# A change to a kernel

A Trainium2 kernel in raw Bass. Each change is traced through the code before it is run; then its result is given, and at the end why.

## The inputs

From the reference program:

~~~python
kernel_name = 'mk_lm_tower_d1_tok_ids768_r4_78b94b'
~~~

The reference program's inputs, by name, type and shape:

~~~text
x: int32 [16, 128]
mask_BS_i1_0: int32 [16, 128]
L0_tok_word_emb: float32 [50257, 192]
L0_tok_pos_emb: float32 [512, 192]
L0_tok_type_emb: float32 [2, 192]
L0_tok_ln_gamma: float32 [192]
L0_tok_ln_beta: float32 [192]
L0_attn_w_qkv: float32 [576, 192]
L0_attn_w_proj: float32 [192, 192]
L0_attn_b_proj: float32 [192]
L0_ffn_Wsc: float32 [192, 4]
L0_ffn_bsc: float32 [4]
L0_ffn_W1c: float32 [4, 192, 768]
L0_ffn_b1c: float32 [4, 768]
L0_ffn_W2c: float32 [4, 768, 192]
L0_ffn_b2c: float32 [4, 192]
L0_ffn_Wsu: float32 [192, 4]
L0_ffn_bsu: float32 [4]
L0_ffn_W1u: float32 [4, 192, 768]
L0_ffn_b1u: float32 [4, 768]
L0_ffn_W2u: float32 [4, 768, 192]
L0_ffn_b2u: float32 [4, 192]
~~~

## The kernel

This version passes the check below. Parts that the changes do not touch are left out, as marked.

~~~python
from contextlib import ExitStack
import concourse.bass as bass
from concourse import mybir
F32 = mybir.dt.float32
F16 = mybir.dt.float16
BF16 = mybir.dt.bfloat16
I32 = mybir.dt.int32
ALU = mybir.AluOpType
ACT = mybir.ActivationFunctionType
AX = mybir.AxisListType.X
ds = bass.ds
P = 128
SEQS = 16
NT = SEQS
N = NT * P
D = 192
D2 = D - P
DX = 2 * P
HEADS = 12
HD = D // HEADS
# ... lines 21 to 26 stand in the diff
CAP = N // E
LAG = 6
TC = NT + E - 1
# ... lines 30 to 35 stand in the diff
SCORE = HD ** -0.5
WE = 2 * F + FC * D
W1 = 3 * F
# ... lines 39 to 44 left out
def upto(engine, semaphore, count):
    if not isinstance(count, int) or count > 0:
        engine.wait_ge(semaphore, count)
def clip(count, most):
    return min(count, most) if isinstance(count, int) else count
def within(i, n):
    return not isinstance(i, int) or 0 <= i < n
def build(nc, ids, types, word, pos, type_emb, gamma, beta, wqkvp, b_proj,
          wr, wexp, b1, b2, xrows, out):
    with ExitStack() as ctx:
        def sb(name, shape, dt):
            return ctx.enter_context(nc.sbuf_tensor(name, shape, dt))
        def sem(name):
            return ctx.enter_context(nc.semaphore(name))
        ident = sb("ident", [P, P], F32)
        before = sb("before", [P, P], F16)
# ... lines 61 to 67 stand in the diff
        token1 = sb("token1", [P, NT], F32)
        iota_m = sb("iota_m", [P, STEPS], F32)
        ranked = sb("ranked", [P, E], F32)
# ... lines 71 to 76 left out
        gamma_sb = sb("gamma_sb", [P, D], F32)
        beta_sb = sb("beta_sb", [P, D], F32)
        bproj_sb = sb("bproj_sb", [P, D], F32)
# ... lines 80 to 86 stand in the diff
        w_tmp = sb("w_tmp", [P, AC], F16)
        stage = sb("stage", [P, 4096], F32)
        w1_f = sb("w1_f", [P, 2, 2 * F], F32)
# ... lines 90 to 100 left out
        rstd = sb("rstd", [P, 2, 3], F32)
        xn = sb("xn", [P, 2, DX], F32)
        att = sb("att", [P, DX], F32)
# ... lines 104 to 110 stand in the diff
        negmax = sb("negmax", [P, RG, CH], F32)
        probs = sb("probs", [P, RG, CH, P], F32)
        probs_t = sb("probs_t", [P, RG, CH, P], F32)
        rden = sb("rden", [P, HEADS, 1], F32)
# ... lines 115 to 133 left out
        scale = sb("scale", [P, R2], F32)
# ... lines 135 to 161 left out
        scale_c = scale[:, :].rearrange("p (i r) -> p i r", r=2)[:, :, 0]
        st = stage
        bias_f = st[:, 2 * AC:2 * AC + 2 * D].rearrange("p (a d) -> p a d", a=2)
        bias_m = st[:, 2 * AC + 2 * D:2 * AC + 4 * D].rearrange("p (a d) -> p a d", a=2)
# ... lines 166 to 177 left out
        bank = ctx.enter_context(nc.psum_tensor("bank", [P, 8, 512], F32))
        V_BANK, X2_BANK, T_BANK, Q_BANK = 4, 5, 6, 7
# ... lines 180 to 188 left out
        s_dconst = sem("s_dconst")
# ... lines 190 to 193 left out
        s_ve, s_rs = sem("s_ve"), sem("s_rs")
        s_hg, s_h, s_bias, s_xn = sem("s_hg"), sem("s_h"), sem("s_bias"), sem("s_xn")
        s_T, s_Thi, s_Tlo = sem("s_T"), sem("s_Thi"), sem("s_Tlo")
# ... lines 197 to 203 stand in the diff
        s_PTe = [sem(f"s_PTe{r}") for r in range(RG)]
        s_OT, s_OB = sem("s_OT"), sem("s_OB")
        s_O, s_rd, s_att = sem("s_O"), sem("s_rd"), sem("s_att")
        s_xn2 = sem("s_xn2")
# ... lines 208 to 228 left out
        def lookup(engine, found, first, n):
            got = nc.values_load_multi_w_load_instructions(
                experts[0:1, ds(first, n)], engines=[engine], min_val=0, max_val=2 * E - 1,
                skip_runtime_bounds_check_because="a count of E - 1 comparisons, plus 0 or E")[1]
# ... lines 233 to 236 left out
        def _(sp):
            sp.dma_start(ids_sb[:, :], ids).then_inc(s_ids, 16)
            sp.dma_start(pos_sb[:, :], pos).then_inc(s_emb, 16)
            sp.dma_start(wide(ty[:, :, :]), type_emb.broadcast_to([P, 2 * D])).then_inc(s_emb, 16)
            sp.dma_start(types_sb[:, :], types).then_inc(s_emb, 16)
            sp.dma_start(gamma_sb[:, :], gamma.broadcast_to([P, D])).then_inc(s_small, 16)
            sp.dma_start(beta_sb[:, :], beta.broadcast_to([P, D])).then_inc(s_small, 16)
            sp.wait_ge(s_word[0], 16)
            sp.dma_start(st[:, 0:AC], wqkvp[0]).then_inc(s_wqkv, 16)
            sp.dma_start(st[:, AC:2 * AC], wqkvp[1]).then_inc(s_wqkv, 16)
            sp.dma_start(bproj_sb[:, :], b_proj.broadcast_to([P, D])).then_inc(s_bproj, 16)
# ... lines 248 to 257 left out
            def body(i):
# ... lines 259 to 268 left out
                if within(n, NT):
                    sp.wait_ge(s_xn2, n + 1)
# ... lines 271 to 274 left out
            sp.dma_start(wide(b2_sb[:, :, :]), b2.broadcast_to([P, 2 * E * D])).then_inc(s_b2, 16)
# ... lines 276 to 278 left out
        def _(pool):
# ... lines 280 to 291 left out
            pool.iota(low_heads_i[:, :], pattern=[[0, 1]], base=0, channel_multiplier=1).then_inc(s_const, 1)
            def word_rows(n):
                pool.indirect_dma_start(
                    out=h[:, n, :], out_offset=None, in_=word,
                    in_offset=bass.IndirectOffsetOnAxis(ap=ids_sb[:, n:n + 1], axis=0)).then_inc(s_word[n % 4], 16)
            def embedding(n):
                pool.wait_ge(s_word[n % 4], 16 * (n // 4 + 1))
                pool.tensor_tensor(h[:, n, :], h[:, n, :], pos_sb[:, :], ALU.add).then_inc(s_add, 1)
            def roots(n):
                upto(pool, s_mv[0], clip(n + 1, NT))
                upto(pool, s_mv[1], clip(n, NT))
                upto(pool, s_mv[2], n - LAG + 1)
                pool.tensor_scalar(vare[:, :], mv[:, n % 2, :, 1], EPS, None, ALU.add).then_inc(s_ve, 1)
                upto(pool, s_h, clip(n - 1, NT))
                pool.wait_ge(s_ve, n + 1)
                pool.tensor_tensor(rstd[:, n % 2, :], vare[:, :], minus_half[:, :], ALU.pow).then_inc(s_rs, 1)
            def first_norm(n):
                pool.wait_ge(s_rs, n + 2)
                upto(pool, s_T, n - 1)
                at = (n + 1) % 2
                for lo, to in ((0, 0), (P, D)):
                    pool.tensor_scalar(xn[:, n % 2, to:to + D - lo], h[:, n, lo:], mv[:, at, 1, 0:1], rstd[:, at, 1:2],
                                       ALU.subtract, ALU.mult).then_inc(s_xn, 1)
            def second_norm(n):
                pool.wait_ge(s_rs, n + LAG + 1)
                upto(pool, s_X2, n - 1)
                upto(pool, s_x, 32 * (n - 1))
                at = (n + LAG) % 2
                pool.tensor_scalar(xn2[:, n % 2, 0:D], h2[:, n % 2, :], mv[:, at, 2, 0:1], rstd[:, at, 2:3],
                                   ALU.subtract, ALU.mult).then_inc(s_xn2, 1)
            pool.wait_ge(s_ids, 16)
            word_rows(0)
            word_rows(1)
            word_rows(2)
            pool.wait_ge(s_pt, 2)
            pool.wait_ge(s_zero, 3)
            embedding(0)
            embedding(1)
            roots(0)
            embedding(2)
            roots(1)
            word_rows(3)
            roots(2)
            first_norm(1)
# ... lines 336 to 360 stand in the diff
                               scale_c.unsqueeze(2).broadcast_to([P, NT, TC]), ALU.mult).then_inc(s_pperm, 1)
            pool.wait_ge(s_x, 32 * NT)
            pool.wait_ge(s_out0, 16 * NT)
            def gather(g):
# ... lines 365 to 367 left out
                pool.indirect_dma_start(
                    out=xg[:, g % GB, :], out_offset=None, in_=xrows,
                    in_offset=bass.IndirectOffsetOnAxis(ap=idx_in[:, g:g + 1], axis=0)).then_inc(s_gather[g % GB], 16)
            def scatter(o):
# ... lines 372 to 377 left out
                pool.indirect_dma_start(
                    out=out, out_offset=bass.IndirectOffsetOnAxis(ap=idx_out[:, o:o + 1], axis=0),
                    in_=y[:, o % YB, :], in_offset=None, bounds_check=N - 1, oob_is_err=False,
                    compute_op=ALU.add).then_inc(s_scatter[o % YB], 16)
# ... lines 382 to 391 left out
        def _(act_e):
            act_e.wait_ge(s_wqkv, 32)
            act_e.wait_ge(s_const, 5)
            act_e.activation(w_hi[:, :], st[:, 0:AC], ACT.Copy, scale=XS).then_inc(s_whi, 1)
# ... lines 396 to 402 stand in the diff
                if n % 2 == 0:
                    act_e.activation(e_w[:, x, 0:F], w1_f[:, x % 2, 0:F], ACT.Copy, scale=XS).then_inc(s_ehi, 1)
                else:
                    upto(act_e, s_esplit, n - 1)
                    act_e.activation(masked[:, :], w1_f[:, x % 2, F:2 * F], ACT.Copy,
                                     scale=low_rows[:, :]).then_inc(s_ehi, 1)
# ... lines 409 to 416 stand in the diff
                    upto(act_e, s_PT[r], n)
                    for c in range(CH):
                        ins = act_e.activation(probs[:, r, c, :], bank[:, r, c * P:(c + 1) * P], ACT.Exp,
                                               bias=negmax[:, r, c:c + 1], scale=1.0)
                    ins.then_inc(s_P[r], 1)
            def turned(n, r):
                if within(n, NT):
                    act_e.wait_ge(s_PT[r], n + 1)
                    upto(act_e, s_O, n)
                    act_e.activation(probs_t[:, r, :, :].rearrange("p c k -> p (c k)"),
                                     bank[:, r, 0:QC], ACT.Copy).then_inc(s_PTe[r], 1)
            def rows_hi(n):
                if within(n, NT + 3):
                    act_e.wait_ge(s_T, n + 1)
                    upto(act_e, s_VY, n)
                    lo, hi = (0 if within(n, NT) else DX), (2 * DX if within(n - 3, NT) else DX)
                    act_e.activation(t_hi[:, lo:hi], bank[:, T_BANK, lo:hi], ACT.Copy, scale=XS).then_inc(s_Thi, 1)
            def second_rows(n):
                if within(n, NT):
                    act_e.wait_ge(s_X2, n + 1)
                    upto(act_e, s_VY, n + 5)
                    act_e.activation(x2t[:, :, :].rearrange("p a t -> p (a t)"), bank[:, X2_BANK, 0:DX],
                                     ACT.Copy).then_inc(s_x2t, 1)
            def attended(n):
                if within(n, NT):
                    act_e.wait_ge(s_O, n + 1)
                    upto(act_e, s_OB, n)
                    act_e.activation(o_t[:, :], bank[:, Q_BANK, 0:QC], ACT.Copy).then_inc(s_OT, 1)
            def halves_hi(i):
                if i in at_step:
# ... lines 447 to 463 stand in the diff
            act_e.activation(ex[:, :, :], lg[:, :, :], ACT.Exp).then_inc(s_ex, 1)
            act_e.activation(warm[:, :], ident[0:1, 0:1], ACT.Gelu).then_inc(s_warm, 1)
            act_e.wait_ge(s_warm, 2)
            def expert_hi(t):
                act_e.wait_ge(s_XT, t + 1)
                upto(act_e, s_H[1], t - 1)
                act_e.activation(xg_hi[:, t % 2, :], bank[:, 4, 0:DX], ACT.Copy,
                                 scale=XS).then_inc(s_xhi, 1)
# ... lines 472 to 475 left out
            for t in range(TT):
# ... lines 477 to 485 left out
                for half in range(2):
                    act_e.wait_ge(s_H[half], t + 1)
                    for f in range(half * 3, half * 3 + 3):
                        ins = act_e.activation(
                            act[:, par, f * P:(f + 1) * P],
                            bank[:, 2 * par + half, (f % 3) * P:(f % 3 + 1) * P],
                            ACT.Gelu, bias=b1_sb[:, ds(found[t], 1), f:f + 1].rearrange("p a b -> p (a b)"),
                            scale=UN)
                    ins.then_inc(s_g[half], 1)
        @block.vector
        def _(dve):
            stt = dve.scalar_tensor_tensor
            dve.wait_ge(s_const, 5)
            dve.tensor_scalar(low_heads_i[:, :], low_heads_i[:, :], HD, None, ALU.bitwise_and).then_inc(s_r, 1)
# ... lines 500 to 506 stand in the diff
            dve.wait_ge(s_emb, 16 * 3)
            dve.tensor_tensor(pos_sb[:, :], pos_sb[:, :], ty[:, 0, :], ALU.add).then_inc(s_pt, 1)
# ... lines 509 to 513 left out
            def projection_bias(part):
                if part == 0:
                    dve.wait_ge(s_bproj, 16)
                    dve.memset(row_xs[:, :], XS).then_inc(s_bias, 1)
                    dve.tensor_scalar(bias_f[:, 0, :], bproj_sb[:, :], VS / UN / XS, None, ALU.mult).then_inc(s_bias, 1)
# ... lines 519 to 524 left out
            def projection_bias_1():
                dve.wait_ge(s_bias, 3)
                dve.tensor_tensor(bias_f[:, 1, :], bias_f[:, 0, :], bias_h[:, 0, :], ALU.subtract).then_inc(s_bias, 1)
                dve.tensor_scalar(bias_m[:, 0, :], bias_h[:, 0, :], ident[:, 0:1], None, ALU.mult).then_inc(s_bias, 1)
                dve.wait_ge(s_bias, 5)
                dve.tensor_copy(bias_h[:, 1, :], bias_f[:, 1, :]).then_inc(s_bias, 1)
            def projection_bias_2():
                dve.wait_ge(s_bias, 6)
                stt(out=bias_m[:, 1, :], in0=bias_h[:, 1, :], scalar=ident[:, 1:2], in1=bias_m[:, 0, :], op0=ALU.mult,
                    op1=ALU.add).then_inc(s_bias, 1)
                dve.tensor_tensor(bias_f[:, 1, :], bias_f[:, 1, :], bias_h[:, 1, :], ALU.subtract).then_inc(s_bias, 1)
                dve.wait_ge(s_bias, 8)
                stt(out=bias_rows[:, :], in0=bias_f[:, 1, :], scalar=ident[:, 2:3], in1=bias_m[:, 1, :], op0=ALU.mult,
                    op1=ALU.add).then_inc(s_bias, 1)
            def split_lo(a, b):
                dve.wait_ge(s_whi, 1)
                stt(out=w_lo[:, a:b], in0=st[:, a:b], scalar=XS, in1=w_hi[:, a:b], op0=ALU.mult,
                    op1=ALU.subtract).then_inc(s_wsplit, 1)
            def split_mix(a, b):
                dve.wait_ge(s_whi, 2)
                stt(out=w_mix[:, a:b], in0=st[:, AC + a:AC + b], scalar=XS, in1=w_tmp[:, a:b], op0=ALU.mult,
                    op1=ALU.subtract).then_inc(s_wsplit, 1)
# ... lines 547 to 550 left out
            def bn_aggr(m, n, at, used, count):
                if within(n, NT):
                    upto(dve, used, count)
                    dve.wait_ge(s_st[m], n + 1)
                    dve.bn_aggr(out=mv[:, at, m, :], in_=stats[:, m, :]).then_inc(s_mv[m], 1)
            def piece_lo(n):
# ... lines 557 to 559 left out
                stt(out=e_w[:, x, F + n % 2 * F:2 * F + n % 2 * F], in0=w1_f[:, x % 2, n % 2 * F:(n % 2 + 1) * F],
                    scalar=XS, in1=high, op0=ALU.mult, op1=ALU.subtract).then_inc(s_esplit, 1)
            def maxima(n, r):
                if within(n, NT):
                    dve.wait_ge(s_S[r // 2], n + 1)
                    upto(dve, s_P[r], n)
                    dve.tensor_reduce(negmax[:, r, :], bank[:, r, 0:QC].rearrange("p (c k) -> p c k", c=CH),
                                      AX, ALU.max, negate=True).then_inc(s_max[r], 1)
            def type_rows(n):
                if within(n, NT):
                    dve.wait_ge(s_add, n + 1)
                    stt(out=h[:, n, :], in0=ty[:, 1, :], scalar=types_f[:, n:n + 1], in1=h[:, n, :], op0=ALU.mult,
                        op1=ALU.add).then_inc(s_e, 1)
            def scaled(n):
                if within(n, NT):
                    if n == 0:
                        dve.wait_ge(s_small, 16 * 2)
                    dve.wait_ge(s_mv[0], n + 1)
                    stt(out=h[:, n, :], in0=h[:, n, :], scalar=mv[:, n % 2, 0, 0:1], in1=gamma_sb[:, :],
                        op0=ALU.subtract, op1=ALU.mult).then_inc(s_hg, 1)
            def embedded(n):
                if within(n, NT):
                    dve.wait_ge(s_rs, n + 1)
                    dve.wait_ge(s_hg, n + 1)
                    stt(out=h[:, n, :], in0=h[:, n, :], scalar=rstd[:, n % 2, 0:1], in1=beta_sb[:, :],
                        op0=ALU.mult, op1=ALU.add).then_inc(s_h, 1)
            def rows_lo(n):
                if within(n, NT + 3):
                    dve.wait_ge(s_Thi, n + 1)
                    lo, hi = (0 if within(n, NT) else DX), (2 * DX if within(n - 3, NT) else DX)
                    stt(out=t_lo[:, lo:hi], in0=bank[:, T_BANK, lo:hi], scalar=XS, in1=t_hi[:, lo:hi],
                        op0=ALU.mult, op1=ALU.subtract).then_inc(s_Tlo, 1)
# ... lines 592 to 599 stand in the diff
                    upto(dve, s_O, n - 1)
                    dve.tensor_scalar(v_sb[:, n % 2, :, 0:HD],
                                      bank[:, V_BANK, 0:D].rearrange("p (h e) -> p h e", h=HEADS),
                                      UN * VS, None, ALU.mult).then_inc(s_v, 1)
            def normalised(n):
                if within(n, NT):
                    dve.wait_ge(s_OB, n + 1)
                    o = bank[:, X2_BANK, 0:QC].rearrange("p (h e) -> p h e", h=HEADS)
                    dve.reciprocal(rden[:, :, :], o[:, :, HD:HD + 1]).then_inc(s_rd, 1)
                    dve.wait_ge(s_rd, n + 1)
                    upto(dve, s_T, n + 3)
                    for h0, at in ((0, 0), (P // HD, D)):
                        g = HEADS - h0
                        dve.tensor_tensor(att[:, at:at + g * HD].rearrange("p (h e) -> p h e", h=g),
                                          o[:, h0:HEADS, 0:HD], rden[:, h0:HEADS, :].broadcast_to([P, g, HD]),
                                          ALU.mult).then_inc(s_att, 1)
            def residual(n):
                if within(n, NT):
                    dve.wait_ge(s_VY, n + 4)
                    upto(dve, s_out0, 16 * (n - 1))
                    upto(dve, s_xn2, n - 1)
                    stt(out=h2[:, n % 2, :], in0=bank[:, V_BANK, D:2 * D], scalar=UN / VS,
                        in1=h[:, n, :], op0=ALU.mult, op1=ALU.add).then_inc(s_h2, 1)
            def logits_out(n):
                if within(n, NT):
                    dve.wait_ge(s_VY, n + 6)
                    dve.tensor_copy(wide(logits[:, ds(n, 1), :]),
                                    bank[:, V_BANK, QC:QC + 2 * E]).then_inc(s_lg, 1)
            def halves_lo(i):
                if i in at_step:
# ... lines 630 to 636 stand in the diff
            def stats_of_e(n):
                bn_stats(0, h[:, n % NT, :], s_e, n)
            def stats_of_h(n):
# ... lines 640 to 642 left out
            def first_rows():
                dve.wait_ge(s_rs, 2)
                for lo, to in ((0, 0), (P, D)):
# ... lines 646 to 679 stand in the diff
            count = [1]
            def own(*written):
                for ins in written:
# ... lines 683 to 686 left out
            spread = lambda t, n: t.unsqueeze(2).broadcast_to([P, n, E])
            in_order = lambda t, n: t.unsqueeze(1).broadcast_to([P, n, E])
            common = pmax[:, :].rearrange("p (i r) -> p i r", r=2)[:, :, 0]
            oh_r = oh[:, :, :].rearrange("p (i r) e -> p i r e", r=2)
            scale_r = scale[:, :].rearrange("p (i r) -> p i r", r=2)
# ... lines 692 to 701 left out
            own(stt(out=chosen[:, :, :], in0=lg[:, :, :], scalar=0.0, in1=in_order(ranked[:, :], R2),
                    op0=ALU.is_ge, op1=ALU.mult))
# ... lines 704 to 707 left out
            own(dve.tensor_reduce(den[:, :], ex[:, :, :], AX, ALU.add),
# ... lines 709 to 711 left out
            def probabilities_2():
                own(dve.tensor_tensor(pmax[:, :], ex_max[:, :], rec[:, :], ALU.mult))
            def probabilities_3():
                own(dve.reciprocal(pm_rec[:, :], pmax[:, :]))
            def probabilities_4():
                own(dve.tensor_tensor(scale[:, :], pmax[:, :], pm_rec[:, :], ALU.mult))
            def route_in():
                dve.wait_ge(s_rank, 1)
                own(stt(out=late[:, 0, :, :], in0=bank[:, 7, 0:NT * E].rearrange("p (i e) -> p i e", e=E),
                        scalar=float(CAP), in1=rkx[:, 0:NT, :], op0=ALU.is_ge, op1=ALU.mult),
                    dve.tensor_tensor(late[:, 1, :, :], under[:, :, :], oh_r[:, :, 0, :], ALU.mult))
                own(dve.tensor_tensor(late[:, 2, :, :], late[:, 0, :, :], late[:, 1, :, :], ALU.add))
                own(dve.tensor_reduce(dropped[:, :], late[:, 2, :, :], AX, ALU.add))
                dve.tensor_tensor(ohx[:, 0:NT, :], oh_r[:, :, 1, :], spread(dropped[:, :], NT),
                                  ALU.mult).then_inc(s_ohx, 1)
            def route_kept():
                dve.wait_ge(s_ohx, 2)
                own(dve.tensor_reduce(valid[:, :], ohx[:, 0:NT, :], AX, ALU.add))
                own(dve.tensor_tensor(tokv[:, :], token1[:, :], valid[:, :], ALU.mult),
                    dve.tensor_tensor(scv[:, :], scale_r[:, :, 1], valid[:, :], ALU.mult))
            pre = bank[:, 7, 0:NT * E].rearrange("p (i e) -> p i e", e=E)
            def route_ranks(u):
                dve.wait_ge(s_pre, u + 1)
                own(dve.tensor_tensor(pos3[:, :, :], pre, ohx[:, 0:NT, :], ALU.mult),
                    dve.tensor_tensor(held[:, :, :], bank[:, 7, NT * E:(NT + 1) * E].unsqueeze(2).broadcast_to([P, E, NT]),
                                      iota_r[:, :].unsqueeze(1).broadcast_to([P, E, NT]), ALU.is_gt))
                with nc.allow_low_precision(reason="sums of one whole number and zeros"):
                    own(dve.tensor_reduce(ends[:, 0, E:], held[:, :, :], AX, ALU.add),
                        dve.tensor_reduce(slot_i[:, 0, :], pos3[:, :, :], AX, ALU.add))
                own(dve.tensor_tensor(ends[:, 1, E:], ends[:, 0, E:], ends[:, 0, E - 1:2 * E - 1], ALU.add),
                    dve.tensor_scalar(slot_lo[:, :], slot_i[:, 0, :], P - 1, None, ALU.bitwise_and))
            def route_tiles(u):
                own(dve.tensor_tensor(ends[:, 2, E:], ends[:, 1, E:], ends[:, 1, E - 2:2 * E - 2], ALU.add),
# ... lines 745 to 811 left out
            def ranks_in():
# ... lines 813 to 818 left out
                dve.tensor_tensor(rkx[:, 0:NT, :], same[:, :, :], oh_r[:, :, 0, :], ALU.mult).then_inc(s_rkx, 1)
# ... lines 820 to 822 left out
            def rows_lo(t):
                dve.wait_ge(s_xhi, t + 1)
                stt(out=xg_lo[:, t % 2, :], in0=bank[:, 4, 0:DX], scalar=XS,
                    in1=xg_hi[:, t % 2, :], op0=ALU.mult, op1=ALU.subtract).then_inc(s_xlo, 1)
            def rows_out(o):
# ... lines 828 to 831 left out
                dve.tensor_tensor(yb[:, :], bank[:, 5, 0:D], wide(b2_sb[:, ds(found[o], 1), :]), ALU.add).then_inc(s_yb, 1)
# ... lines 833 to 835 left out
                dve.tensor_scalar(y[:, o % YB, :], yb[:, :], slot_scale[:, o:o + 1], None, ALU.mult).then_inc(s_y, 1)
# ... lines 837 to 841 left out
            own(dve.tensor_tensor(keys[:, :, :], oh_r[:, :, 0, :], spread(common, NT), ALU.mult))
            rows_lo(0)
            for t in range(TT + 2):
# ... lines 845 to 849 left out
                if t + 1 < TT:
                    rows_lo(t + 1)
# ... lines 852 to 873 left out
        def _(pe):
            pe.wait_ge(s_const, 5)
            def transposed(b, at, rows):
                pe.transpose(bank[:, b, at:at + P], rows[:, 0:P], ident[:, :])
                return pe.transpose(bank[:, b, at + P:at + DX], rows[:, P:DX], ident[:, :])
# ... lines 879 to 882 left out
            def parts(col, n):
                return w_hi[:, col:col + n], w_lo[:, col:col + n], w_mix[:, col:col + n]
            x0h, x1h = t_hi[:, 0:P], t_hi[:, P:DX]
# ... lines 886 to 907 stand in the diff
                ins.then_inc(done, 1)
            def turn(n, r):
                if within(n, NT):
                    pe.wait_ge(s_P[r], n + 1)
                    for c in range(CH):
                        ins = pe.transpose(bank[:, r, c * P:(c + 1) * P], probs[:, r, c, :], ident[:, :])
                    ins.then_inc(s_PT[r], 1)
# ... lines 915 to 921 stand in the diff
                        ins = transposed(T_BANK, 0, xn[:, n % 2, :])
                        if not first or n < 3:
                            ins.then_inc(s_T, 1)
# ... lines 925 to 931 stand in the diff
                    if not first or n + 3 >= NT:
                        ins.then_inc(s_T, 1)
            def second_t(n):
                if within(n, NT):
                    pe.wait_ge(s_xn2, n + 1)
                    upto(pe, s_x2t, n)
                    pe.wait_ge(s_att, 2 * clip(n + 3, NT))
                    ins = transposed(X2_BANK, 0, xn2[:, n % 2, :])
                    ins.then_inc(s_X2, 1)
            def weighted(n):
                if within(n, NT):
                    for r in range(RG):
                        pe.wait_ge(s_PTe[r], n + 1)
                    pe.wait_ge(s_v, n + 2)
                    pe.wait_ge(s_q, clip(n + 2, NT))
                    upto(pe, s_OT, n)
# ... lines 948 to 954 stand in the diff
                if within(n, NT):
# ... lines 956 to 962 stand in the diff
                    heads_of(0, Q_BANK, s_Q)
            def turned_back(n):
                if within(n, NT):
                    pe.wait_ge(s_OT, n + 1)
                    upto(pe, s_x2t, n - 2)
                    for c in range(CH):
                        ins = pe.transpose(bank[:, X2_BANK, c * P:(c + 1) * P], o_t[:, c * P:(c + 1) * P], ident[:, :])
                    ins.then_inc(s_OB, 1)
            def values_of(m):
                if within(m, NT + 5):
                    upto(pe, s_v, clip(m, NT) + 1)
                    upto(pe, s_h2, clip(m - 3, NT))
                    upto(pe, s_lg, m - 5)
# ... lines 976 to 989 stand in the diff
                            pe.matmul(to, lhs, rhs, start=False, stop=False)
                        ins = pe.matmul(to, a1l, mix, start=False, stop=True)
                    if within(m - 5, NT):
                        if m == 5:
                            pe.wait_ge(s_biases, 16 * 2)
                        pe.wait_ge(s_x2t, m - 4)
                        at = bank[:, V_BANK, QC:QC + 2 * E]
                        pe.matmul(at, x2t[:, 0, :], wr_sb[:, 0, :], start=True, stop=False)
# ... lines 998 to 1016 stand in the diff
                pe.matmul(at, before[:, :], of[:, :, :].rearrange("p i e -> p (i e)"), start=True, stop=False)
                for n in range(NT):
                    pe.matmul(bank[:, 7, (n + 1) * E:(NT + 1) * E], ones[:, :],
                              of[:, n:n + 1, :].broadcast_to([P, NT - n, E]), start=False, stop=False,
                              skip_group_check=True)
                ins = pe.matmul(at, ones[:, :], of[:, NT:, :].broadcast_to([P, NT + 1, E]), start=False, stop=True)
# ... lines 1023 to 1046 left out
            for t in range(TT + 1):
# ... lines 1048 to 1067 left out
                if t < TT:
# ... lines 1069 to 1072 left out
                    for half in range(2):
                        upto(pe, s_g[half], t - 1)
                        for f in range(3 * half, 3 * half + 3):
                            hi, lo, mix = (w1[:, par, n * F + f * P:n * F + (f + 1) * P] for n in range(3))
                            ins = five(bank[:, 2 * par + half, (f % 3) * P:(f % 3 + 1) * P],
                                       ((hi, x0h), (lo, x0h), (hi, x0l), (mix, x1h), (mix, x1l)))
                        ins.then_inc(s_H[half], 1)
# ... lines 1080 to 1089 left out
_ORDER = ["ids", "types", "word", "pos", "type_emb", "gamma", "beta", "wqkvp", "b_proj", "wr", "wexp", "b1", "b2"]
def kernel(**inputs):
    import numpy as np
# ... lines 1093 to 1095 left out
    a = {k: np.asarray(v) for k, v in inputs.items()}
    laid = {}
    laid["ids"] = a["x"].T
    laid["types"] = a["mask_BS_i1_0"].T
    laid["word"] = a["L0_tok_word_emb"]
    laid["pos"] = a["L0_tok_pos_emb"][:P]
    laid["type_emb"] = a["L0_tok_type_emb"].reshape(1, 2 * D)
    laid["gamma"] = a["L0_tok_ln_gamma"][None]
    laid["beta"] = a["L0_tok_ln_beta"][None]
    laid["b_proj"] = a["L0_attn_b_proj"][None]
# ... lines 1106 to 1114 stand in the diff
    w1 = np.concatenate([a["L0_ffn_W1c"], a["L0_ffn_W1u"]])
    w2 = np.concatenate([a["L0_ffn_W2c"], a["L0_ffn_W2u"]])
    laid["wexp"] = np.concatenate([
        np.concatenate([*halves(w1[e]), w2[e].reshape(FC, P, D).transpose(1, 0, 2).reshape(P, FC * D)], axis=1)
        for e in range(2 * E)], axis=1)
    laid["b1"] = np.concatenate([a["L0_ffn_b1c"], a["L0_ffn_b1u"]]).reshape(2 * E, FC, P).transpose(2, 0, 1)
    laid["b2"] = np.concatenate([a["L0_ffn_b2c"], a["L0_ffn_b2u"]]).reshape(1, 2 * E * D)
    nc = bacc.Bacc("TRN2", target_bir_lowering=False, num_devices=1)
    arrays, args = {}, []
    for name in _ORDER:
        arrays[f"in_{name}"] = np.ascontiguousarray(laid[name])
        args.append(nc.dram_tensor(f"in_{name}", laid[name].shape, mb.dt.from_np(laid[name].dtype),
# ... lines 1127 to 1131 left out
    return got.reshape(SEQS, P, D)
~~~

## The check

Each version is built for the chip and then run in the instruction-level simulator with its race detector on. The run must end, and the outputs must be finite and agree with the reference within bounds. A version can fail by a data race, a semaphore race, a deadlock, NaN or inf, wrong values, a read of memory that it has not written, or a refusal by the build. The simulator fills memory that was never written with NaN and refuses most reads of bytes that still belong to an earlier tile.

## Change 1, to the kernel above

~~~diff
--- before.py
+++ after.py
@@ -21,6 +21,7 @@
 RG = 4
 CH = HEADS // RG
 QC = CH * P
+QW = 2 * P
 F = 768
 FC = F // P
 E = 4
@@ -30,6 +31,7 @@
 TU = (N - CAP) // P + E - 1
 TT = TC + TU
 EPS = 1e-5
+HEAD = (0, 2, 4, 6, 1, 3, 5, 7, 8, 10, 9, 11)
 XS = 2.0 ** 11
 VS = 2.0 ** -3
 UN = 1.0 / (XS * XS)
@@ -61,7 +63,7 @@
         ones = sb("ones", [P, P], F16)
         low_rows = sb("low_rows", [P, 1], F32)
         low_heads_i = sb("low_heads_i", [P, 1], I32)
-        low_heads = sb("low_heads", [P, 1], F32)
+        masks = sb("masks", [P, CH], F32)
         minus_half = sb("minus_half", [P, 3], F32)
         iota_s = sb("iota_s", [P, P], F32)
         iota_t = sb("iota_t", [P, TC], F32)
@@ -80,7 +82,7 @@
         wr_sb = sb("wr_sb", [P, 2, 2 * E], F32)
         b1_sb = sb("b1_sb", [P, 2 * E, FC], F32)
         b2_sb = sb("b2_sb", [P, 2 * E, D], F32)
-        AC = 2 * QC + D + D
+        AC = 2 * QW + D + D
         w_hi = sb("w_hi", [P, AC], F16)
         w_lo = sb("w_lo", [P, AC], F16)
         w_mix = sb("w_mix", [P, AC], F16)
@@ -104,7 +106,7 @@
         t_hi = sb("t_hi", [P, 2 * DX], F16)
         t_lo = sb("t_lo", [P, 2 * DX], F16)
         warm = sb("warm", [1, 1], F32)
-        q_sb = sb("q_sb", [P, 2, QC], F32)
+        q_sb = sb("q_sb", [P, 2, QW], F32)
         k_sb = sb("k_sb", [P, 2, QC], F32)
         v_sb = sb("v_sb", [P, 2, HEADS, 2 * HD], F32)
         o_t = sb("o_t", [P, QC], F32)
@@ -197,7 +199,7 @@
         s_Q, s_K, s_VY = sem("s_Q"), sem("s_K"), sem("s_VY")
         s_q, s_k = sem("s_q"), sem("s_k")
         s_v, s_h2 = sem("s_v"), sem("s_h2")
-        s_S = [sem(f"s_S{r}") for r in range(RG)]
+        s_S = [sem(f"s_S{half}") for half in range(2)]
         s_max = [sem(f"s_max{r}") for r in range(RG)]
         s_P = [sem(f"s_P{r}") for r in range(RG)]
         s_PT = [sem(f"s_PT{r}") for r in range(RG)]
@@ -336,25 +338,25 @@
             embedding(3)
             word_rows(4)
             word_rows(5)
-            embedding(4)
+            word_rows(6)
             for table, pattern, base, each in ((iota_s, [[1, P]], 0, 0), (iota_t, [[1, TC]], 0, 0),
                                                (token1, [[P, NT]], 1, 1), (iota_m, [[1, STEPS]], 1, 0),
                                                (ranked, [[-1, E]], E, 0), (iota_r, [[P, NT]], 0, 0)):
                 pool.iota(table[:, :], pattern=pattern, base=base, channel_multiplier=each,
                           allow_small_or_imprecise_dtypes=True).then_inc(s_const, 1)
             def body(i):
-                if i < -1:
+                if i < -2:
                     return
-                if within(i + 4, NT + LAG):
-                    roots(i + 4)
-                if within(i + 3, NT):
-                    first_norm(i + 3)
-                if 3 <= i + 7 < NT:
-                    word_rows(i + 7)
-                if within(i - 2, NT):
-                    second_norm(i - 2)
                 if within(i + 6, NT):
                     embedding(i + 6)
+                if within(i + 5, NT + LAG):
+                    roots(i + 5)
+                if within(i + 4, NT):
+                    first_norm(i + 4)
+                if 6 <= i + 9 < NT:
+                    word_rows(i + 9)
+                if within(i - 1, NT):
+                    second_norm(i - 1)
             each_step(body)
             pool.wait_ge(s_pperm_in, 1)
             pool.tensor_tensor(oh_m[:, :, 1, 0:TC], oh_t[:, :, 0:TC],
@@ -396,7 +398,6 @@
             act_e.activation(w_tmp[:, :], st[:, AC:2 * AC], ACT.Copy, scale=low_rows[:, :]).then_inc(s_whi, 1)
             act_e.activation(warm[:, :], ident[0:1, 0:1], ACT.Exp).then_inc(s_warm, 1)
             act_e.wait_ge(s_warm, 1)
-            act_e.wait_ge(s_dconst, 1)
             def piece_hi(n):
                 x = n // 2
                 act_e.wait_ge(s_exp[x % 2], 16 * (x // 2 + 1))
@@ -409,8 +410,8 @@
             def queries(n):
                 if within(n, NT):
                     act_e.wait_ge(s_Q, n + 1)
-                    act_e.activation(q_sb[:, n % 2, :], bank[:, Q_BANK, 0:QC], ACT.Copy,
-                                     scale=low_heads[:, :]).then_inc(s_q, 1)
+                    act_e.activation(q_sb[:, n % 2, :], bank[:, Q_BANK, 0:QW], ACT.Copy,
+                                     scale=UN * SCORE).then_inc(s_q, 1)
             def exps(n, r):
                 if within(n, NT):
                     act_e.wait_ge(s_max[r], n + 1)
@@ -447,17 +448,17 @@
                     piece_hi(at_step[i])
             def body(i):
                 exps(i - 1, 0)
-                attended(i - 2)
-                exps(i - 1, 1)
+                halves_hi(i)
                 exps(i - 1, 3)
                 exps(i - 1, 2)
-                queries(i)
                 turned(i - 1, 1)
                 turned(i - 1, 0)
+                queries(i)
+                turned(i - 1, 3)
                 turned(i - 1, 2)
-                turned(i - 1, 3)
-                halves_hi(i)
                 rows_hi(i + 1)
+                exps(i, 1)
+                attended(i - 1)
                 second_rows(i - 4)
             each_step(body)
             act_e.wait_ge(s_shifted, 1)
@@ -500,7 +501,13 @@
             dve.wait_ge(s_r, 1)
             dve.memset(v_sb[:, :, :, HD:], 1.0).then_inc(s_v, 1)
             dve.wait_ge(s_v, 1)
-            dve.tensor_scalar(low_heads[:, :], low_heads_i[:, :], UN * SCORE / HD, None, ALU.mult).then_inc(s_dconst, 1)
+            dve.tensor_scalar(masks[:, 1:2], low_heads_i[:, :], UN / HD, None, ALU.mult).then_inc(s_dconst, 1)
+            dve.tensor_scalar(masks[:, 0:1], low_heads_i[:, :], -UN / HD, UN, ALU.mult, ALU.add).then_inc(s_dconst, 1)
+            dve.wait_ge(s_dconst, 2)
+            for c in range(2):
+                rows = slice(c * (P // 2), (c + 1) * (P // 2))
+                dve.tensor_copy(masks[rows, 2:3], masks[rows, c:c + 1]).then_inc(s_dconst, 1)
+            dve.wait_ge(s_dconst, 4)
             dve.memset(mv[:, :, :, :].rearrange("p a m c -> p (a m c)"), 1.0).then_inc(s_zero, 1)
             for n in range(2):
                 dve.memset(xn2[:, n, D:DX], 1.0).then_inc(s_zero, 1)
@@ -592,8 +599,12 @@
             def keys_out(n):
                 if within(n, NT):
                     dve.wait_ge(s_K, n + 1)
-                    upto(dve, s_S[RG - 1], n - 1)
-                    dve.tensor_scalar(k_sb[:, n % 2, :], bank[:, T_BANK, 0:QC], UN, None, ALU.mult).then_inc(s_k, 1)
+                    upto(dve, s_S[1], n - 1)
+                    dve.tensor_tensor(k_sb[:, n % 2, 0:QW].rearrange("p (c k) -> p c k", c=2),
+                                      bank[:, T_BANK, 0:P].unsqueeze(1).broadcast_to([P, 2, P]),
+                                      masks[:, 0:2].unsqueeze(2).broadcast_to([P, 2, P]), ALU.mult).then_inc(s_k, 1)
+                    dve.tensor_scalar(k_sb[:, n % 2, QW:], bank[:, T_BANK, P:QW], masks[:, 2:3], None,
+                                      ALU.mult).then_inc(s_k, 1)
             def values_out(n):
                 if within(n, NT):
                     dve.wait_ge(s_VY, n + 1)
@@ -630,7 +641,7 @@
                     piece_lo(at_step[i])
             def maxima(n, r):
                 if within(n, NT):
-                    dve.wait_ge(s_S[r], n + 1)
+                    dve.wait_ge(s_S[r // 2], n + 1)
                     upto(dve, s_P[r], n)
                     dve.tensor_reduce(negmax[:, r, :], bank[:, r, 0:QC].rearrange("p (c k) -> p c k", c=CH),
                                       AX, ALU.max, negate=True).then_inc(s_max[r], 1)
@@ -646,34 +657,34 @@
                     dve.tensor_scalar(xn[:, 0, to:to + D - lo], h[:, 0, lo:], mv[:, 1, 1, 0:1], rstd[:, 1, 1:2],
                                       ALU.subtract, ALU.mult).then_inc(s_xn, 1)
             def body(i):
+                stats_of_e(i + 3)
+                bn_aggr(0, i + 3, (i + 3) % 2, s_rs, i + 3 - 1)
+                bn_aggr(2, i - 3, (i - 3 + LAG) % 2, s_xn2, i - 3 - 1)
+                logits_out(i - 5)
+                bn_aggr(1, i + 2, (i + 2 + 1) % 2, s_xn, 2 * (i + 2 - 1))
+                if i == -1:
+                    split_lo(0, 2 * QW)
+                    split_mix(0, 2 * QW)
+                maxima(i, 1)
+                rows_lo(i + 1)
+                if i == -1:
+                    split_lo(2 * QW, AC)
+                    split_mix(2 * QW, AC)
+                maxima(i, 0)
+                values_out(i)
+                maxima(i, 3)
+                maxima(i, 2)
+                type_rows(i + 4)
+                keys_out(i + 1)
+                scaled(i + 3)
                 if i == -2:
                     first_rows()
-                bn_aggr(2, i - 3, (i - 3 + LAG) % 2, s_xn2, i - 3 - 1)
-                maxima(i, 3)
-                logits_out(i - 5)
-                maxima(i, 2)
-                values_out(i)
-                keys_out(i + 1)
+                embedded(i + 3)
                 normalised(i - 1)
-                type_rows(i + 4)
-                scaled(i + 3)
                 halves_lo(i)
-                embedded(i + 3)
-                stats_of_e(i + 4)
+                residual(i - 2)
                 stats_of_h(i + 3)
-                residual(i - 2)
-                bn_aggr(1, i + 3, (i + 3 + 1) % 2, s_xn, 2 * (i + 3 - 1))
                 stats_of_h2(i - 2)
-                bn_aggr(0, i + 4, (i + 4) % 2, s_rs, i + 4 - 1)
-                if i == -2:
-                    split_lo(0, 2 * QC)
-                    split_mix(0, 2 * QC)
-                maxima(i + 1, 0)
-                rows_lo(i + 2)
-                maxima(i + 1, 1)
-                if i == -2:
-                    split_lo(2 * QC, AC)
-                    split_mix(2 * QC, AC)
                 if i in (-1, 0, 1):
                     projection_bias(i + 1)
             each_step(body)
@@ -886,22 +897,23 @@
             x0l, x1l = t_lo[:, 0:P], t_lo[:, P:DX]
             a0h, a1h = t_hi[:, DX:DX + P], t_hi[:, DX + P:]
             a0l, a1l = t_lo[:, DX:DX + P], t_lo[:, DX + P:]
-            def scores(n):
+            def scores(n, half):
                 if within(n, NT):
                     pe.wait_ge(s_q, n + 1)
-                    pe.wait_ge(s_k, n + 1)
-                    for r in range(RG):
+                    pe.wait_ge(s_k, 2 * (n + 1))
+                    pair = (2 * half, 2 * half + 1)
+                    for r in pair:
                         upto(pe, s_PTe[r], n)
                     for c in range(CH):
                         cols = slice(c * P, (c + 1) * P)
-                        for r in range(RG):
+                        of = c // 2 * P
+                        for r in pair:
                             rows = slice(32 * r, 32 * r + 32)
-                            ins = pe.matmul(bank[:, r, cols], q_sb[rows, n % 2, cols], k_sb[rows, n % 2, cols],
+                            ins = pe.matmul(bank[:, r, cols], q_sb[rows, n % 2, of:of + P], k_sb[rows, n % 2, cols],
                                             start=True, stop=True)
-                            if c == CH - 1:
-                                ins.then_inc(s_S[r], 1)
+                    ins.then_inc(s_S[half], 1)
             def heads_of(base_col, b, done):
-                for c in range(CH):
+                for c in range(2):
                     hi, lo, mix = parts(base_col + c * P, P)
                     ins = five(bank[:, b, c * P:(c + 1) * P],
                                ((hi, x0h), (lo, x0h), (hi, x0l), (mix, x1h), (mix, x1l)))
@@ -915,7 +927,7 @@
             def embedded_t(n, first):
                 if within(n, NT + 3):
                     if first:
-                        upto(pe, s_k, clip(n, NT))
+                        upto(pe, s_k, 2 * clip(n, NT))
                         upto(pe, s_Tlo, n)
                     if within(n, NT):
                         pe.wait_ge(s_xn, 2 * n + 2)
@@ -925,7 +937,7 @@
             def attended_t(n, first):
                 if within(n, NT):
                     if first:
-                        upto(pe, s_k, clip(n + 3, NT))
+                        upto(pe, s_k, 2 * clip(n + 3, NT))
                         upto(pe, s_Tlo, n + 3)
                     pe.wait_ge(s_att, 2 * (n + 1))
                     ins = transposed(T_BANK, DX, att[:, :])
@@ -948,7 +960,7 @@
                     for c in range(CH):
                         for r in range(RG):
                             ins = pe.matmul(bank[32 * r:32 * r + 32, Q_BANK, c * P:(c + 1) * P],
-                                            v_sb[:, n % 2, RG * c + r, :], probs_t[:, r, c, :],
+                                            v_sb[:, n % 2, HEAD[RG * c + r], :], probs_t[:, r, c, :],
                                             start=True, stop=True)
                     ins.then_inc(s_O, 1)
             def keys_of(n):
@@ -956,7 +968,7 @@
                     pe.wait_ge(s_Tlo, n + 1)
                     if n == 0:
                         pe.wait_ge(s_wsplit, 2)
-                    heads_of(QC, T_BANK, s_K)
+                    heads_of(QW, T_BANK, s_K)
             def queries_of(n):
                 if within(n, NT):
                     upto(pe, s_OT, n - 1)
@@ -976,14 +988,14 @@
                     if m == 0:
                         pe.wait_ge(s_wsplit, 4)
                     if within(m, NT):
-                        hi, lo, mix = parts(2 * QC, D)
+                        hi, lo, mix = parts(2 * QW, D)
                         ins = five(bank[:, V_BANK, 0:D],
                                    ((x0h, hi), (x0h, lo), (x0l, hi), (x1h, mix), (x1l, mix)))
                     if within(m - 3, NT):
                         pe.wait_ge(s_Tlo, m + 1)
                         if m == 3:
                             pe.wait_ge(s_bias, 9)
-                        hi, lo, mix = parts(2 * QC + D, D)
+                        hi, lo, mix = parts(2 * QW + D, D)
                         to = bank[:, V_BANK, D:2 * D]
                         pe.matmul(to, row_xs[:, :], bias_rows[:, :], start=True, stop=False)
                         for lhs, rhs in ((a0h, hi), (a0h, lo), (a0l, hi), (a1h, mix)):
@@ -998,19 +1010,20 @@
                         ins = pe.matmul(at, x2t[:, 1, :], wr_sb[:, 1, :], start=False, stop=True)
                     ins.then_inc(s_VY, 1)
             def body(i):
-                turn(i - 1, 3)
-                turn(i - 1, 2)
-                values_of(i)
-                embedded_t(i + 1, True)
-                attended_t(i - 2, False)
-                scores(i)
                 second_t(i - 4)
                 weighted(i - 1)
+                scores(i, 1)
                 keys_of(i + 1)
+                turn(i, 1)
+                queries_of(i + 1)
                 turn(i, 0)
                 turned_back(i - 1)
-                queries_of(i + 1)
-                turn(i, 1)
+                values_of(i + 1)
+                embedded_t(i + 2, True)
+                turn(i, 3)
+                turn(i, 2)
+                attended_t(i - 1, False)
+                scores(i + 1, 0)
             each_step(body)
             def counts(of, done):
                 at = bank[:, 7, 0:(NT + 1) * E]
@@ -1106,9 +1119,9 @@
     def halves(w):
         return np.stack([w[:P], np.concatenate([w[P:], w[P:]])])
     w = a["L0_attn_w_qkv"].T
-    twice = [np.repeat(w[:, n * D:(n + 1) * D].reshape(D, HEADS, 1, HD), 2, axis=2).reshape(D, QC)
-             for n in range(2)]
-    laid["wqkvp"] = halves(np.concatenate(twice + [w[:, 2 * D:], a["L0_attn_w_proj"].T], axis=1))
+    twice = [np.concatenate([w[:, n * D:(n + 1) * D], w[:, n * D + P:(n + 1) * D]], axis=1) for n in range(2)]
+    proj = a["L0_attn_w_proj"].T.reshape(HEADS, HD, D)[list(HEAD)].reshape(D, D)
+    laid["wqkvp"] = halves(np.concatenate(twice + [w[:, 2 * D:], proj], axis=1))
     wr = np.concatenate([a["L0_ffn_Wsc"], a["L0_ffn_Wsu"]], axis=1)
     br = np.concatenate([a["L0_ffn_bsc"], a["L0_ffn_bsu"]])[None]
     laid["wr"] = np.stack([wr[:P], np.concatenate([wr[P:], br, np.zeros_like(wr[P + 1:])])]).transpose(1, 0, 2)
~~~

### Trace

1. Hunks in order.
- Constants: `QW = 256`, tuple `HEAD`. `low_heads` becomes `masks` [P,3]. `AC` goes 1152 to 896. `q_sb` shrinks to 2x256.
- `s_S` becomes two semaphores.
- Pool: prologue and body order shift by one step.
- ACT: the `s_dconst` wait goes, `queries` gets an immediate scale, and the body is reordered.
- DVE: `masks` is built, `keys_out` becomes two instructions (`s_k` +2), `maxima` waits `s_S[r // 2]`, and the body is reordered.
- PE: `scores(n, half)`, `heads_of` with 2 blocks, `s_k` waits doubled, `HEAD` in `weighted`, column bases on `QW`, body reordered.
- Host: `twice` and `proj` layout.

2. Head layout. Each `twice` has 192 + 64 = 256 columns, and 512 + 192 + 192 = 896 = `AC`. Block 0 holds heads 0..7 on 16 rows each. Block 1 holds heads 8..11 on rows 0-63 and again on rows 64-127. `low_heads_i & 16` gives 0 or 16, so `masks` column 1 is UN on odd 16-row groups and column 0 is 16*(-UN/16)+UN = 0 there and UN elsewhere. Column 2 takes column 0 on rows 0-63 and column 1 on rows 64-127.
Keys c=0 keep heads 0,2,4,6; c=1 keep 1,3,5,7; c=2 keep 8,10 then 9,11. That is `HEAD` at `RG * c + r`. Queries use `c // 2 * P` = 0,0,128, and the unmasked partner head meets zero keys. `att` comes out in `HEAD` order, and `proj` rows are permuted by the same list. Scale: q has UN*SCORE, k has UN, as before. Values agree.

3. Operands and first writers. Is `masks` ready before use? Both columns are followed by `dve.wait_ge(s_dconst, 2)`, the copies by wait 4; all three columns and all 128 rows are written. `keys_out` has one PSUM input and one SBUF input, within the VectorE limit in the Trainium skill's PSUM page. ACT no longer reads the mask, and its uses of `low_rows` rest on `act_e.wait_ge(s_const, 5)`, not on the removed wait. `heads_of` writes columns 0:256 of Q and T, exactly what `queries` and `keys_out` read.

4. Can `s_S[half]` rise before bank 2*half is complete? It sits on the last matmul (c=2, r=2*half+1). The skill's TensorE page states that matmuls complete in program order even across tiles, and a single increment on the last is sound. Each row tile has its own bank. `maxima` 0,1 use S[0] and 2,3 use S[1]. Closed.

5. Buffer reuse under the split.
- `k_sb[n % 2]`: `upto(dve, s_S[1], n - 1)` means scores(n-2,1) is done, and half 0 came earlier in the PE stream.
- `q_sb`: `queries(n)` waits only `s_Q` n+1, but `queries_of(n)` is issued in PE body n-1 after scores(n-1,1), so scores(n-2) is complete.
- Score banks: scores waits PTe >= n; turn waits P >= n+1; exps follows max.

6. Shared PSUM banks.
- T: `embedded_t(n)` waits `s_k` 2n (keys_out(n-1), both halves) and `s_Tlo` n; `keys_of(n)` waits Tlo n+1.
- Q: `weighted(i-1)` waits q >= i+1, OT >= i-1; `queries_of(i+1)` waits OT >= i, so attended(i-1) has read weighted(i-1).
- X2: `second_t(i-4)` waits att 2(i-1), so normalised(i-2) has read turned_back(i-2); `turned_back(i-1)` waits x2t i-3, covering second_t(i-4).
- V: `values_of(i+1)` waits v i+2, h2 i-2, lg i-4; each latest reader is covered.
- `t_hi`: rows_hi(n) waits VY n, and keys_of and queries_of of n-1 precede values_of(n-1) on PE.

7. Start-up, for deadlock. DVE i=-4: type_rows(0). i=-3: stats_of_e(0), aggr(0,0), scaled(0); embedded(0) needs roots(0), whose inputs are ready. i=-2: aggr(0,1), aggr(1,0), then `first_rows` waits rs 2 from roots(1): satisfied. PE i=-2: embedded_t(0) needs xn 2: satisfied.
i=-1: aggr(0,2) and aggr(1,1) open roots(2), then first_norm(1) and embedding(3), which type_rows(3) needs. Split part one precedes rows_lo(0), so keys_of(0) gets wsplit 2; values_of(0) gets 4 from the part after it. ACT rows_hi(0) runs on T=1. keys_out(0) makes s_k 2, embedded_t(1) needs xn 4, and scores(0,0) needs queries(0) in ACT body 0, with nothing older blocking it.

8. Pool lists. Prologue: words 0..6, embeddings 0..3, roots 0..2, norm 1. Body -2: embedding(4), roots(3), first_norm(2), word_rows(7). No index is skipped or doubled. Does `s_word[n % 4]` mix two gathers? word_rows(i+9) follows embedding(i+6), so row i+5 was already awaited. Closed. roots(3) overwrites `rstd` slot 1, which `first_rows` reads: it needs mv0 4 from DVE body 0, later than body -2.
`s_xn` has two producers: first_norm(1) needs roots(2), hence aggr(1,1) in DVE body -1, behind first_rows.

9. Middle trip i=5. PE weighted(4) needs PTe 5: ACT body 5, whose queries(5) needs Q 6 from PE body 4. keys_of(6) needs Tlo 7: DVE rows_lo(6) after maxima(5,1), needing S[0] 6 from PE body 4, and rows_hi(6), needing T 7 and VY 6 from PE body 4.
turn(5,1) needs exps(5,1) in ACT body 5; attended(4) needs O 5, already issued. turn(5,0) needs exps(5,0) at the head of ACT body 6; before it second_rows(1) needs X2 2 from second_t(1) at the head of PE body 5. values_of(6) needs v 7: values_out(5) on VY 6. embedded_t(7) needs k 14: keys_out(6), after maxima(5,3) and (5,2) on S[1] 6; and xn 16: first_norm(7) in Pool body 3, after roots(8), whose mv0 9, mv1 8 and mv2 3 come at the top of DVE body 5. attended_t(4) needs att 10: normalised(4) on OB 5 and T 7. scores(6,0) needs queries(6), open after turned(5,1) and turned(5,0). No wait points forward into its own chain.

10. Statistics. aggr(1,n) writes slot (n+1)%2 after xn 2(n-1), so first_norm(n-2) and roots(n-1) are done. aggr(2,n) waits xn2 n-1; the early case aggr(2,0) in body 3 follows embedded(5), which waited rs 6, past roots(4).

11. Last trips. `s_k` ends at 32 and `embedded_t` clips to 32. attended_t(15) is at i=16, T=19 for rows_hi(18) at i=17. values_of(20) at i=19 needs x2t 16 from ACT body 19; second_rows(15) needs VY 20 from values_of(19) at i=18. logits_out(15) at i=20 is unchanged. Bank 7 is free after turned_back(15), which waited OT 16.

12. `AC` shrinks; `bias_f`/`bias_m` end at 1792 + 768 = 2560 of 4096. Whether the aliases in lines 166 to 177 depend on the old width is left out.

13. Weighing: no fault found. The riskiest new access is `queries` overwriting `q_sb[n % 2]` with no wait on scores; the `s_Q` wait plus PE order closes it. Hidden aliases remain the small risk. The forecast is a pass.

Verdict before the run: it passes the check (chance of passing: 85 in 100).

### Result

The version passed the check. It also gave the right result on a Trainium2 chip.

## Why change 1 passed

A near version deadlocked:

~~~text
DeadlockException: Deadlock detected!
simulate(): machine quiescent with 7 timeline(s) still parked — deadlock:
  Core 0: PL waits for an instruction of its own.
  Core 0: PL is stuck at I-297 (TensorTensor, kernel.py:301): s_word2 (Sem111) is 16 and must be >= 32. PL I-326 (DMACopy, kernel.py:296) would add 16, but comes 19 instructions after this wait, on the same engine; 1 more instruction would add to it.
  Core 0: SP is stuck at I-70 (DMACopy, kernel.py:269): s_h2 (Sem159) is 0 and must be >= 1. DVE I-3510 (TensorScalarPtr, kernel.py:631) would add 1, but comes 11 instructions after I-3493, where DVE is stuck; 15 more instructions would add to it.
[cut]
~~~

From that version to this one:

~~~diff
--- before.py
+++ after.py
@@ -339,4 +339,5 @@
             word_rows(4)
             word_rows(5)
+            word_rows(6)
             for table, pattern, base, each in ((iota_s, [[1, P]], 0, 0), (iota_t, [[1, TC]], 0, 0),
                                                (token1, [[P, NT]], 1, 1), (iota_m, [[1, STEPS]], 1, 0),
@@ -1011,6 +1012,6 @@
             def body(i):
                 second_t(i - 4)
+                weighted(i - 1)
                 scores(i, 1)
-                weighted(i - 1)
                 keys_of(i + 1)
                 turn(i, 1)
~~~

The row gathers are the easiest place to break. `embedding(n)` waits on `s_word[n % 4]` for `16 * (n // 4 + 1)`, so row 6 needs `s_word[2]` at 32. Row 2 supplies 16, and `word_rows(6)` must supply the rest. The new Pool body cannot issue it. `word_rows(i + 9)` would give row 6 only at i=-3, where `if i < -2:` returns, and its first call, at i=-2, is `word_rows(7)`. The added prologue line `word_rows(6)` keeps the list whole. `embedding(2)` has already awaited row 2 there, so the two gathers on that semaphore are not mixed.

The near version lacks that line. Its message has Pool stuck at a TensorTensor with `s_word2` at 16, needing 32. The next adder is 19 instructions later on the same engine, likely `word_rows(10)` at i=1, behind `embedding(6)` at i=0. The one further adder is likely `word_rows(14)`. Pool is in-order here, so it waits for itself. SP, stuck on `s_h2`, is likely a consequence.

The near version also has `scores(i, 1)` ahead of `weighted(i - 1)`. The printed part of the message does not involve that swap, and the swap alone was not run. The deciding rule comes from the code and the message: a wait must not depend on a later instruction of its own queue.

The trace in hindsight. Step 8 decided it: it lists "words 0..6" in the prologue and `word_rows(7)` in body -2, and finds no index skipped or doubled, which is exactly what the near version lacks. Steps 7, 9 and 11 recount correctly for the other queues. Step 13 named `q_sb` as the riskiest access rather than the row list, but its closing argument holds: `queries_of(n)` follows `scores(n - 1, 1)` on PE. No step that the verdict rests on is false, though step 1 is loose where it says the Pool order shifts "by one step": the gathers move two steps, from `word_rows(i + 7)` to `word_rows(i + 9)`, and `embedding(i + 6)` keeps its index. The pass settles, for the simulator, the doubt in step 12 about aliases in left-out lines, and the separate chip run gave the right result. Step 12 rested on left-out lines.

To carry over. When a prefetch is moved to a longer distance in a loop whose first trips return early, list every index issued by prologue and body together, and check that each is issued before the wait that needs it on the same queue.
